# A change to a kernel

A Trainium2 kernel in raw Bass. Each change is traced through the code before it is run; then its result is given, and at the end why.

## The inputs

The reference program's inputs, by name, type and shape:

~~~text
L0_attn_hidden_states: float32 [2, 2048, 128]
L0_attn_rel_pos: float32 [1]
L0_attn_Wq: float32 [128, 128]
L0_attn_Wk: float32 [128, 128]
L0_attn_Wv: float32 [128, 128]
L0_attn_Wo: float32 [128, 128]
L0_ffn_Wg: float32 [128, 8]
L0_ffn_W1: float32 [8, 128, 256]
L0_ffn_W2: float32 [8, 256, 128]
~~~

## The kernel

This version passes the check below. Parts that the changes do not touch are left out, as marked.

~~~python
from contextlib import ExitStack
import concourse.bass as bass
from concourse import mybir
F32 = mybir.dt.float32
F32R = mybir.dt.float32r
U32 = mybir.dt.uint32
ALU = mybir.AluOpType
ACT = mybir.ActivationFunctionType
AX_X = mybir.AxisListType.X
P = 128
HEADS = 8
DH = P // HEADS
CHUNK = 64
PAIRS = HEADS // 2
PW = 2 * DH
TILE = 512
GROUPS = TILE // P
CHUNKS = TILE // CHUNK
TILES = 8
BATCHES = 2
PER_BATCH = TILES // BATCHES
EXPERTS = 8
TOP = 2
HIDDEN = 256
HALVES = HIDDEN // P
LN_EPS = 1e-5
TOP_EPS = 1e-8
PARTS = 4
PER_PART = EXPERTS // PARTS
DMA = 16
AHEAD = 1
X_RING = 6
XT_RING = 3
X2T_RING = 3
STAT_RING = 4
LAG = 3
SHARED_FROM = 6
C_CENTER = 0
C_FIRST = C_CENTER + P
C_EVEN = C_FIRST
C_ODD = C_EVEN + 1
C_IDENT = C_ODD + 1
C_DQ = C_IDENT + P
C_DK = C_DQ + CHUNK
C_DECAY = C_DK + P
C_SECOND = C_DECAY + HEADS * CHUNK
C_SMASK = C_SECOND
C_SDECAY = C_SMASK + PW
C_IOTA = C_SDECAY + PW * (CHUNKS + 1)
C_ALL = C_IOTA + EXPERTS
def place(s):
    return (s % BATCHES) * PER_BATCH + s // BATCHES
def buffers(s):
    return 1 if s == 1 else 0
def before(s):
    return 0 if s < 2 else 1 if s == 2 else s
def build(nc, x, x_tr, wq, wk, wv, wo, wg, w1, w2, constants, scratch, out):
    x_t = x.rearrange("b (t g p) d -> (b t) p g d", g=GROUPS, p=P)
    out_t = out.rearrange("b (t g p) d -> (b t) p g d", g=GROUPS, p=P)
    row = EXPERTS * TILE
    with ExitStack() as ctx:
        def sb(name, shape, dt=F32):
            return ctx.enter_context(nc.sbuf_tensor(name, shape, dt))
        def sem(name):
            return ctx.enter_context(nc.semaphore(name))
# ... lines 66 to 71 left out
        w2_hi, w2_lo = (sb(n, [P, EXPERTS * HALVES, P], F32R) for n in ("w2_hi", "w2_lo"))
        x_all = sb("x_all", [P, X_RING, GROUPS, P])
        x_t_in = sb("x_t_in", [P, XT_RING, TILE])
        minus_half = sb("minus_half", [P, GROUPS])
        half = sb("half", [P, GROUPS * TOP])
# ... lines 77 to 88 left out
        def two(name, width, where):
            at = taken[where]
            taken[where] = at + width
            return sb(name, [P, width])[:], (act_place if where == "act" else scale_place)[:, at:at + width]
# ... lines 93 to 101 left out
        update = sb("update", [P, BATCHES, PW, CHUNKS + 1])
        state = sb("state", [P, BATCHES, PW, CHUNKS + 1])
        x_hi = sb("x_hi", [P, X2T_RING, TILE], F32R)
        x_lo = sb("x_lo", [P, X2T_RING, TILE], F32R)
        top = sb("top", [P, GROUPS])
        logit_sum = sb("logit_sum", [P, GROUPS, EXPERTS])
# ... lines 108 to 119 left out
        spread = sb("spread", [P, GROUPS, TOP, EXPERTS])
        combine_r = sb("combine_r", [P, EXPERTS, GROUPS])
        combine_t = sb("combine_t", [EXPERTS * GROUPS, P])
        late = scale[:, 1].rearrange("p e t -> p (e t)")
        w1_in = late[:, 0:EXPERTS * HIDDEN].rearrange("p (e h) -> p e h", h=HIDDEN)
        w2_in = late[:, EXPERTS * HIDDEN:2 * EXPERTS * HIDDEN].rearrange("p (n d) -> p n d", d=P)
        y_t = sb("y_t", [P, GROUPS, P])
        out_sb = sb("out_sb", [P, GROUPS, P])
        zeros = sb("zeros", [P, P])
        table_load = sb("table_load", [P, 1])
        h_ps = ctx.enter_context(nc.psum_tensor("h_ps", [P, 2, HALVES, TILE], F32))
        y_ps = ctx.enter_context(nc.psum_tensor("y_ps", [P, TILE], F32))
        bank = [ctx.enter_context(nc.psum_tensor(f"bank{i}", [P, TILE], F32)) for i in range(3)]
        b0 = (bank[0][:], h_ps[:, 0, 0])
        b1 = (bank[1][:], h_ps[:, 0, 1])
        b2 = (bank[2][:], h_ps[:, 1, 0])
        late_bank = bank[1][:]
        center_bank = (y_ps[:], h_ps[:, 1, 1])
        def v_bank(s):
            return b1[buffers(s)] if s < 2 else b2[0]
        def score_bank(s, pair):
            return (b0, b1, b2, b0)[pair][buffers(s)]
        def chunk_bank(s, c):
            return (b1, b2)[c][buffers(s)]
        def root_bank(s):
            return y_ps[:] if s == 0 else b0[0]
        def sum_bank(f):
            return b2[0] if f == TILES - 2 else y_ps[:]
        ident = cst[:, C_IDENT:C_IDENT + P]
        first_loaded, second_loaded = sem("first_loaded"), sem("second_loaded")
        center_loaded, w_center_done, w_center_ready = sem("center_loaded"), sem("w_center_done"), sem("w_center_ready")
        w1_loaded, w2_loaded, wg_loaded = sem("w1_loaded"), sem("w2_loaded"), sem("wg_loaded")
        piece_done, piece_whole, piece_low = sem("piece_done"), sem("piece_whole"), sem("piece_low")
        w2_high, w2_low = sem("w2_high"), sem("w2_low")
        zeroed, exponents_set, spare_zeroed = sem("zeroed"), sem("exponents_set"), sem("spare_zeroed")
        x_loaded = [sem(f"x_loaded{i}") for i in range(X_RING)]
        x_t_loaded = [sem(f"x_t_loaded{i}") for i in range(XT_RING)]
        norm_step = [sem(f"norm_step{i}") for i in range(2)]
        variance_ready = [sem(f"variance_ready{i}") for i in range(2)]
        rstd_ready = [sem(f"rstd_ready{i}") for i in range(2)]
        precision_ready = sem("precision_ready")
        q_done, k_done, v_done, kt_done = sem("q_done"), sem("k_done"), sem("v_done"), sem("kt_done")
        q_m_ready, q_d_ready, k_t_ready = sem("q_m_ready"), sem("q_d_ready"), sem("k_t_ready")
        k_d_ready, v_z_ready = sem("k_d_ready"), sem("v_z_ready")
        qk_done, attn_ready = sem("qk_done"), sem("attn_ready")
        u_done, update_ready, state_ready = sem("u_done"), sem("update_ready"), sem("state_ready")
        av_done, o_t_ready, wo_done, x2_ready = sem("av_done"), sem("o_t_ready"), sem("wo_done"), sem("x2_ready")
        t2_done, x_hi_ready, x_lo_ready = sem("t2_done"), sem("x_hi_ready"), sem("x_lo_ready")
        router_done, logit_sum_ready, top_ready, shifted_ready, logits_ready, expd_ready = (
            sem("router_done"), sem("logit_sum_ready"), sem("top_ready"), sem("shifted_ready"), sem("logits_ready"),
            sem("expd_ready"))
        choose_step, share_ready, root_ready, spread_ready = (
            sem("choose_step"), sem("share_ready"), sem("root_ready"), sem("spread_ready"))
        combine_ready, root_t_done, root_t_ready, root_stored = (
            sem("combine_ready"), sem("root_t_done"), sem("root_t_ready"), sem("root_stored"))
        scale_loaded = [[sem(f"scale_loaded{i}{j}") for j in range(PARTS)] for i in range(2)]
        h_done, act_s_ready, act_hi_ready, act_f_ready = (
            sem("h_done"), sem("act_s_ready"), sem("act_hi_ready"), sem("act_f_ready"))
        pool_low_ready, dve_low_ready = sem("pool_low_ready"), sem("dve_low_ready")
        y_done = sem("y_done")
        y_t_ready, yt_done, out_ready, out_stored = sem("y_t_ready"), sem("yt_done"), sem("out_ready"), sem("out_stored")
        NORM_STEPS = 2
        CHOOSE_STEPS = 9
        PIECES = 1 + EXPERTS // 2
        UNITS = TILES * EXPERTS
        def chunk_of(ap, c):
            return ap[..., CHUNK * c:CHUNK * (c + 1)]
        def by_expert(ap):
            return ap.unsqueeze(2).to_broadcast([P, GROUPS, EXPERTS])
        def dve_lows(u):
            return max(0, u + 1 - SHARED_FROM * EXPERTS)
        def pool_lows(u):
            return HALVES * (u + 1) - dve_lows(u)
        block = ctx.enter_context(nc.Block())
        @block.sync
        def _(sp):
            def load(s):
                if s >= X_RING:
                    sp.wait_ge(out_ready, s - X_RING + 1)
                sp.dma_start(x_all[:, s % X_RING], x_t[place(s)]).then_inc(x_loaded[s % X_RING], DMA)
            def load_transposed(s):
                if s >= XT_RING:
                    sp.wait_ge(v_done, s - XT_RING + 1)
                sp.dma_start(x_t_in[:, s % XT_RING], x_tr[place(s)]).then_inc(x_t_loaded[s % XT_RING], DMA)
            def scales(s):
                sp.wait_ge(root_t_ready, s + 1)
                if s >= 2:
                    for j in range(PARTS):
                        sp.wait_ge(scale_loaded[s % 2][j], DMA * (s // 2))
                sp.dma_start(scratch[s % 2].rearrange("(r p) -> r p", p=P), combine_t[:]).then_inc(root_stored, DMA)
                sp.wait_ge(root_stored, DMA * (s + 1))
                if s == 0:
                    sp.wait_ge(av_done, 2)
                elif s == 1:
                    sp.wait_ge(piece_low, PIECES)
                    sp.wait_ge(w2_low, 4)
                for j in range(PARTS):
                    if s >= 2:
                        sp.wait_ge(act_s_ready, EXPERTS * (s - 2) + PER_PART * (j + 1))
                    part = slice(j * row // PARTS, (j + 1) * row // PARTS)
                    sp.dma_start(scale[:, s % 2].rearrange("p e n -> p (e n)")[:, part],
                                 scratch[s % 2, part].partition_broadcast(P)).then_inc(scale_loaded[s % 2][j], DMA)
            def store(s):
                sp.wait_ge(out_ready, s + 1)
                sp.dma_start(out_t[place(s)], out_sb[:]).then_inc(out_stored, DMA)
            sp.dma_start(cst[:, C_CENTER:C_FIRST], constants[:, C_CENTER:C_FIRST]).then_inc(center_loaded, DMA)
            for n, w in enumerate((wq, wk, wv)):
                sp.dma_start(w_attn[:, n], w).then_inc(center_loaded, DMA)
            load_transposed(0)
            load(0)
            sp.dma_start(cst[:, C_FIRST:C_SECOND], constants[:, C_FIRST:C_SECOND]).then_inc(first_loaded, DMA)
            load_transposed(1)
            load(1)
            sp.dma_start(cst[:, C_SECOND:], constants[:, C_SECOND:]).then_inc(second_loaded, DMA)
            sp.dma_start(w_attn[:, 3], wo).then_inc(second_loaded, DMA)
            sp.dma_start(wg_in[:], wg).then_inc(wg_loaded, DMA)
            sp.dma_start(w1_in, w1.rearrange("e d h -> d e h")).then_inc(w1_loaded, DMA)
            sp.dma_start(w2_in, w2.rearrange("e (n h) d -> h (e n) d", h=P)).then_inc(w2_loaded, DMA)
            load_transposed(2)
            for s in range(2, AHEAD + 3):
                load(s)
            load_transposed(3)
            scales(0)
            for f in range(TILES):
                if f >= 2:
                    store(f - 2)
                if f + 4 < TILES:
                    load(f + 4)
                    load_transposed(f + 4)
                if f + 1 < TILES:
                    scales(f + 1)
            store(TILES - 2)
            store(TILES - 1)
            sp.wait_ge(out_stored, DMA * TILES)
        @block.tensor
        def _(pe):
            def keep_warm(n):
                for _ in range(n):
                    pe.matmul(y_ps[:, 0:P], zeros[:], zeros[:], start=True, stop=True)
            def w1_product(f, e):
                u = EXPERTS * f + e
                if u == 0:
                    pe.wait_ge(piece_low, PIECES)
                    pe.wait_ge(x_hi_ready, 1)
                    pe.wait_ge(x_lo_ready, 1)
                    pe.wait_ge(o_t_ready, 2)
                elif u >= 2:
                    if e == 0:
                        pe.wait_ge(x_hi_ready, f + 1)
                        pe.wait_ge(x_lo_ready, f + 1)
                    pe.wait_ge(act_s_ready, u - 1)
                for n in range(HALVES):
                    cols = slice(n * P, (n + 1) * P)
                    h = h_ps[:, u % 2, n]
                    pe.matmul(h, w1_lo[:, e, cols], x_hi[:, f % X2T_RING], start=True, stop=False)
                    pe.matmul(h, w1_hi[:, e, cols], x_lo[:, f % X2T_RING], start=False, stop=False)
                    last = pe.matmul(h, w1_hi[:, e, cols], x_hi[:, f % X2T_RING], start=False, stop=True)
                last.then_inc(h_done, 1)
            def w2_product(u):
                f, e, r = u // EXPERTS, u % EXPERTS, u % 4
                if u == 0:
                    pe.wait_ge(w2_high, 1)
                    pe.wait_ge(w2_low, 4)
                    pe.wait_ge(root_t_ready, 1)
                elif e == 0 and f < TILES - 2:
                    pe.wait_ge(y_t_ready, f)
                elif e == 0:
                    pe.wait_ge(y_t_ready, f - 1)
                    pe.wait_ge(o_t_ready, TILES)
                y = sum_bank(f)
                pe.wait_ge(act_hi_ready, u + 1)
                for n in range(HALVES):
                    pe.matmul(y, w2_lo[:, HALVES * e + n], act_hi[:, r, n], start=(e == 0 and n == 0), stop=False)
                    pe.matmul(y, w2_hi[:, HALVES * e + n], act_hi[:, r, n], start=False, stop=False)
                pe.wait_ge(pool_low_ready, pool_lows(u))
                if dve_lows(u):
                    pe.wait_ge(dve_low_ready, dve_lows(u))
                for n in range(HALVES):
                    last = pe.matmul(y, w2_hi[:, HALVES * e + n], act_lo[:, r, n], start=False,
                                     stop=(e == EXPERTS - 1 and n == HALVES - 1))
                last.then_inc(y_done, 1)
            def center_attention():
                pe.wait_ge(center_loaded, 4 * DMA)
                pe.matmul(b1[0][:, 0:3 * P], cst[:, C_CENTER:C_CENTER + P], w_attn[:, 0:3].rearrange("p n d -> p (n d)"),
                          start=True, stop=True).then_inc(w_center_done, 1)
            def center_piece(i):
                if i == 0:
                    pe.wait_ge(wg_loaded, DMA)
                elif i == 1:
                    pe.wait_ge(w1_loaded, DMA)
                if i >= 2:
                    pe.wait_ge(piece_whole, i - 1)
                whole = wg_in[:] if i == 0 else w1_in[:, 2 * i - 2:2 * i].rearrange("p e h -> p (e h)")
                pe.matmul(center_bank[i % 2][:, 0:whole.shape[1]], cst[:, C_CENTER:C_CENTER + P], whole,
                          start=True, stop=True).then_inc(piece_done, 1)
            def project_qk(s):
                b = buffers(s)
                if s == 0:
                    pe.wait_ge(w_center_ready, 1)
                pe.wait_ge(x_t_loaded[s % XT_RING], DMA * (s // XT_RING + 1))
                if before(s):
                    pe.wait_ge(o_t_ready, before(s))
                if s == 3:
                    pe.wait_ge(root_t_ready, 2)
                elif s >= 4:
                    pe.wait_ge(out_ready, s - 3)
                pe.matmul(b2[b], w_center[:, 0], x_t_in[:, s % XT_RING], start=True, stop=True).then_inc(q_done, 1)
                pe.matmul(b0[b], w_center[:, 1], x_t_in[:, s % XT_RING], start=True, stop=True).then_inc(k_done, 1)
            def project_v(s):
                b = buffers(s)
                if s >= 2:
                    pe.wait_ge(q_d_ready, s + 1)
                for g in range(GROUPS):
                    last = pe.matmul(v_bank(s)[:, P * g:P * (g + 1)], x_t_in[:, s % XT_RING, P * g:P * (g + 1)],
                                     w_center[:, 2], start=True, stop=True)
                last.then_inc(v_done, 1)
            def transpose_k(s):
                b = buffers(s)
                if s == 0:
                    pe.wait_ge(first_loaded, DMA)
                pe.wait_ge(k_t_ready, s + 1)
                for g in range(GROUPS):
                    last = pe.transpose(b0[b][:, P * g:P * (g + 1)], k_t[b][:, P * g:P * (g + 1)], ident)
                last.then_inc(kt_done, 1)
            def scores(s, pairs):
# ... lines 345 to 376 left out
            def outputs_within(s):
                b = buffers(s)
                pe.wait_ge(attn_ready, PAIRS * (s + 1))
                pe.wait_ge(update_ready, 2 * (s + 1))
                for g in range(GROUPS):
                    for j in range(2):
                        for pair in range(PAIRS):
                            for c in range(2):
                                rows = slice(CHUNK * c, CHUNK * (c + 1))
                                pe.matmul(chunk_bank(s, c)[PW * pair:PW * (pair + 1), CHUNK * g:CHUNK * (g + 1)],
                                          v_z[b][rows, PAIRS * g + pair, 2 * j:2 * j + 2], attn[b][rows, pair, g, j],
                                          start=(g == 0 and j == 0), stop=False, skip_group_check=True)
            def outputs_before(s):
                b = buffers(s)
                pe.wait_ge(state_ready, s + 1)
                for g in range(GROUPS):
                    for c in range(2):
                        for pair in range(PAIRS):
                            rows = slice(PW * pair, PW * (pair + 1))
                            last = pe.matmul(chunk_bank(s, c)[rows, CHUNK * g:CHUNK * (g + 1)],
                                             state[rows, s % 2, :, 2 * g + c], chunk_of(q_d[b][rows], 2 * g + c),
                                             start=False, stop=(g == GROUPS - 1), skip_group_check=True)
                last.then_inc(av_done, 1)
            def project_out(s):
                if s == 0:
                    pe.wait_ge(second_loaded, 2 * DMA)
                elif s == 1:
                    pe.wait_ge(logit_sum_ready, 1)
                pe.wait_ge(o_t_ready, s + 1)
                for g in range(GROUPS):
                    last = pe.matmul(late_bank[:, P * g:P * (g + 1)], o_t[buffers(s)][:, g], w_attn[:, 3], start=True, stop=True)
                last.then_inc(wo_done, 1)
            def transpose_x2(s):
                pe.wait_ge(x2_ready, s + 1)
                for g in range(GROUPS):
                    last = pe.transpose(late_bank[:, P * g:P * (g + 1)], x_all[:, s % X_RING, g], ident)
                last.then_inc(t2_done, 1)
            def route(s):
                r = s % X2T_RING
                pe.wait_ge(x_hi_ready, s + 1)
                pe.wait_ge(x_lo_ready, s + 1)
                if s == 0:
                    pe.wait_ge(piece_low, 1)
                parts = wg_parts[:].rearrange("p n e -> p (n e)")
                for g in range(GROUPS):
                    o = late_bank[:, 2 * EXPERTS * g:2 * EXPERTS * (g + 1)]
                    pe.matmul(o, x_lo[:, r, P * g:P * (g + 1)], parts, start=True, stop=False)
                    last = pe.matmul(o, x_hi[:, r, P * g:P * (g + 1)], parts, start=False, stop=True)
                last.then_inc(router_done, 1)
            def transpose_roots(s):
                pe.wait_ge(combine_ready, s + 1)
                if s == 0:
                    pe.wait_ge(piece_whole, PIECES)
                elif s < TILES - 1:
                    pe.wait_ge(attn_ready, PAIRS * (s + 2))
                else:
                    pe.wait_ge(out_ready, s - 2)
                pe.transpose(root_bank(s)[0:EXPERTS * GROUPS, 0:P], combine_r[:].rearrange("p e g -> p (e g)"),
                             ident).then_inc(root_t_done, 1)
            def transpose_y(f):
                pe.wait_ge(y_t_ready, f + 1)
                if f + AHEAD + 1 < TILES:
                    pe.wait_ge(root_t_ready, f + AHEAD + 2)
                else:
                    pe.wait_ge(out_ready, f)
                for g in range(GROUPS):
                    last = pe.transpose(b0[0][:, P * g:P * (g + 1)], y_t[:, g], ident)
                last.then_inc(yt_done, 1)
            def slot(f, n):
                a, p = f + AHEAD + 1, f + AHEAD
                if p < TILES:
                    if n == 0:
                        project_out(p)
                    if n == 2:
                        transpose_x2(p)
                    if n == (5 if a < TILES else 4):
                        route(p)
                    if n == (12 if a < TILES else 13):
                        transpose_roots(p)
                if a < TILES:
                    if n == 1:
                        project_qk(a)
                    if n == 3:
                        transpose_k(a)
                    if n == 4:
                        project_v(a)
                    if n == 7:
                        scores(a, (0, 1))
                    if n == 9:
                        scores(a, (2, 3))
                    if n == 11:
                        state_updates(a)
                    if n == 13:
                        outputs_within(a)
                    if n == 14:
                        outputs_before(a)
                if f >= 1 and n == 14:
                    transpose_y(f - 1)
            pe.wait_ge(zeroed, 1)
            keep_warm(8)
            center_attention()
            project_qk(0)
            project_v(0)
            transpose_k(0)
# ... lines 481 to 517 left out
                    if EXPERTS * f + e >= LAG:
                        w2_product(EXPERTS * f + e - LAG)
                    if f >= 1 or e >= 4:
                        slot(f, 2 * e + 1)
            for u in range(UNITS - LAG, UNITS):
                w2_product(u)
            transpose_y(TILES - 1)
        @block.vector
        def _(dve):
            def statistics(s, which):
                r, xs = s % STAT_RING, x_all[:, s % X_RING]
                if which == 0:
                    dve.wait_ge(x_loaded[s % X_RING], DMA * (s // X_RING + 1))
                for g in range(GROUPS):
                    last = nc.vector.bn_stats(stats[:, which, r, g], xs[:, g])
                last.then_inc(norm_step[which], 1)
                dve.wait_ge(norm_step[which], NORM_STEPS * s + 1)
                for g in range(GROUPS):
                    last = nc.vector.bn_aggr(moments[:, which, r, g], stats[:, which, r, g])
                last.then_inc(norm_step[which], 1)
                dve.wait_ge(norm_step[which], NORM_STEPS * s + 2)
                if s >= STAT_RING:
                    dve.wait_ge(rstd_ready[which], s - STAT_RING + 1)
                nc.vector.tensor_scalar(variance[:, which, r], moments[:, which, r, :, 1], LN_EPS, None, ALU.add
                                        ).then_inc(variance_ready[which], 1)
                if which == 0:
                    dve.wait_ge(variance_ready[0], s + 1)
                    if s >= STAT_RING:
                        dve.wait_ge(v_z_ready, s - STAT_RING + 1)
                    nc.vector.reciprocal(precision[:, r], variance[:, 0, r]).then_inc(precision_ready, 1)
            def decay_q(s):
                b = buffers(s)
                dve.wait_ge(q_m_ready, s + 1)
                if before(s):
                    dve.wait_ge(av_done, before(s))
                nc.vector.tensor_tensor(
                    q_d[b].rearrange("p (c i) -> p c i", i=CHUNK), b2[b].rearrange("p (c i) -> p c i", i=CHUNK),
                    cst[:, C_DQ:C_DQ + CHUNK].unsqueeze(1).to_broadcast([P, CHUNKS, CHUNK]), ALU.mult
                ).then_inc(q_d_ready, 1)
            def decay_k(s):
                b = buffers(s)
                dve.wait_ge(kt_done, s + 1)
                if before(s):
                    dve.wait_ge(u_done, before(s))
                nc.vector.tensor_tensor(
                    k_d[b], b0[b].rearrange("p (g d) -> p g d", d=P),
                    cst[:, C_DK:C_DK + P].unsqueeze(1).to_broadcast([P, GROUPS, P]), ALU.mult
                ).then_inc(k_d_ready, 1)
# ... lines 566 to 587 left out
            def scan_states(s):
                r = s % 2
                dve.wait_ge(update_ready, 2 * (s + 1))
                if s >= 2:
                    dve.wait_ge(av_done, s - 1)
                nc.vector.tensor_tensor_scan(state[:, r].rearrange("p e c -> p (e c)"),
                                             cst[:, C_SDECAY:C_SDECAY + PW * (CHUNKS + 1)],
                                             update[:, r].rearrange("p e c -> p (e c)"), 0.0, ALU.mult, ALU.add
                                             ).then_inc(state_ready, 1)
            def add_attention(s):
                r, xs = s % STAT_RING, x_all[:, s % X_RING]
                dve.wait_ge(wo_done, s + 1)
                dve.wait_ge(rstd_ready[0], s + 1)
                for g in range(GROUPS):
                    last = nc.vector.scalar_tensor_tensor(
                        out=xs[:, g], in0=late_bank[:, P * g:P * (g + 1)], scalar=rstd[:, 0, r, g:g + 1],
                        in1=xs[:, g], op0=ALU.mult, op1=ALU.add)
                last.then_inc(x2_ready, 1)
                dve.wait_ge(x2_ready, s + 1)
            def low_x(s):
                r = s % X2T_RING
                dve.wait_ge(x_hi_ready, s + 1)
                nc.vector.tensor_tensor(x_lo[:, r], late_bank, x_hi[:, r].bitcast(F32), ALU.subtract
                                        ).then_inc(x_lo_ready, 1)
            def shift_logits(s):
                dve.wait_ge(router_done, s + 1)
                l_ps = late_bank[:, 0:2 * GROUPS * EXPERTS].rearrange("p (g n e) -> p g e n", n=2, e=EXPERTS)
                nc.vector.tensor_reduce(logit_sum[:], l_ps, AX_X, ALU.add).then_inc(logit_sum_ready, 1)
                dve.wait_ge(logit_sum_ready, s + 1)
                nc.vector.tensor_reduce(top[:], logit_sum[:], AX_X, ALU.max).then_inc(top_ready, 1)
                dve.wait_ge(top_ready, s + 1)
                nc.vector.tensor_tensor(shifted[:], logit_sum[:], by_expert(top[:]), ALU.subtract).then_inc(shifted_ready, 1)
                dve.wait_ge(shifted_ready, s + 1)
                dve.wait_ge(rstd_ready[1], s + 1)
                if s >= 1:
                    dve.wait_ge(expd_ready, s)
                nc.vector.tensor_tensor(logits[:], shifted[:], by_expert(rstd[:, 1, s % STAT_RING]), ALU.mult
                                        ).then_inc(logits_ready, 1)
            def choose(s):
                def chosen_step(n):
                    dve.wait_ge(choose_step, CHOOSE_STEPS * s + n)
# ... lines 629 to 631 left out
                last.then_inc(choose_step, 1)
                nc.vector.tensor_reduce(total[:], expd[:], AX_X, ALU.add).then_inc(choose_step, 1)
                chosen_step(1)
                for g in range(GROUPS):
# ... lines 636 to 638 left out
                nc.vector.scalar_tensor_tensor(out=denom[:, 0], in0=total[:], scalar=TOP_EPS, in1=best[:, :, 0],
                                               op0=ALU.mult, op1=ALU.add).then_inc(choose_step, 1)
                chosen_step(3)
                nc.vector.tensor_copy(best_f[:], best_at[:, :, 0:TOP]).then_inc(choose_step, 1)
                chosen_step(4)
                nc.vector.tensor_tensor(denom[:, 1], denom[:, 0], best[:, :, 1], ALU.add).then_inc(choose_step, 1)
                iota = cst[:, C_IOTA:C_IOTA + EXPERTS].unsqueeze(1).to_broadcast([P, GROUPS * TOP, EXPERTS])
                chosen_step(5)
# ... lines 647 to 658 left out
            def spread_roots(s):
# ... lines 660 to 668 left out
                nc.vector.tensor_tensor(combine_r[:].rearrange("p e g -> p g e"), spread[:, :, 0], spread[:, :, 1],
                                        ALU.add).then_inc(combine_ready, 1)
            def scale_h(f, e):
                u = EXPERTS * f + e
                if e % PER_PART == 0:
                    dve.wait_ge(scale_loaded[f % 2][e // PER_PART], DMA * (f // 2 + 1))
                dve.wait_ge(h_done, u + 1)
                if u == 0:
                    dve.wait_ge(wo_done, 2)
                if u >= 2:
                    dve.wait_ge(act_f_ready, u - 1)
                nc.vector.scalar_tensor_tensor(
                    out=act_s[:, u % 2], in0=h_ps[:, u % 2], scalar=0.0,
                    in1=scale[:, f % 2, e].unsqueeze(1).to_broadcast([P, HALVES, TILE]),
                    op0=ALU.max, op1=ALU.mult).then_inc(act_s_ready, 1)
            def low(u):
                if u < SHARED_FROM * EXPERTS:
                    return
                dve.wait_ge(act_f_ready, u + 1)
                dve.wait_ge(y_done, u - 3)
                nc.vector.tensor_tensor(act_lo[:, u % 4, 1], act_f[:, u % 2, 1], act_hi[:, u % 4, 1].bitcast(F32),
                                        ALU.subtract).then_inc(dve_low_ready, 1)
            def add_experts(f):
                dve.wait_ge(yt_done, f + 1)
                if f >= 1:
                    dve.wait_ge(out_stored, DMA * f)
                nc.vector.tensor_tensor(out_sb[:], b0[0].rearrange("p (g d) -> p g d", d=P), x_all[:, f % X_RING],
                                        ALU.add).then_inc(out_ready, 1)
            nc.vector.memset(zeros[:], 0.0).then_inc(zeroed, 1)
            nc.vector.memset(v_flat[0], 0.0).then_inc(zeroed, 1)
            nc.vector.memset(update[:], 0.0).then_inc(zeroed, 1)
            dve.wait_ge(zeroed, 3)
            statistics(0, 0)
            dve.wait_ge(first_loaded, DMA)
# ... lines 703 to 730 left out
            for f in range(TILES):
                a, p, u = f + AHEAD + 1, f + AHEAD, EXPERTS * f
                scale_h(f, 0)
                low(u - 1)
                if f >= 1 and p < TILES:
                    add_attention(p)
                scale_h(f, 1)
                low(u)
                if f >= 1 and a < TILES:
                    decay_q(a)
                if f >= 1 and p < TILES:
                    low_x(p)
                    statistics(p, 1)
                scale_h(f, 2)
                low(u + 1)
                if f >= 1 and a < TILES:
                    decay_k(a)
                if p < TILES <= a:
                    shift_logits(p)
                scale_h(f, 3)
                low(u + 2)
                if f >= 1 and a < TILES:
                    shift_logits(p)
                    decay_scores(a, (0, 1))
# ... lines 755 to 769 left out
                scale_h(f, 6)
                low(u + 5)
                if a + 1 < TILES:
                    statistics(a + 1, 0)
                scale_h(f, 7)
                low(u + 6)
                if f >= 1:
                    add_experts(f - 1)
            low(UNITS - 1)
            add_experts(TILES - 1)
        @block.scalar
        def _(act):
            def copy_centered():
                act.wait_ge(w_center_done, 1)
                nc.scalar.copy(w_center[:].rearrange("p n d -> p (n d)"), b1[0][:, 0:3 * P]).then_inc(w_center_ready, 1)
            def high_piece(i):
                act.wait_ge(piece_done, i + 1)
                hi, whole = ((wg_parts[:, 0], wg_in[:]) if i == 0 else
                             (w[:, 2 * i - 2:2 * i].rearrange("p e h -> p (e h)") for w in (w1_hi, w1_in)))
                nc.scalar.copy(hi, center_bank[i % 2][:, 0:hi.shape[1]])
                nc.scalar.copy(whole, center_bank[i % 2][:, 0:hi.shape[1]]).then_inc(piece_whole, 1)
            def high_second():
                act.wait_ge(w2_loaded, DMA)
                nc.scalar.copy(w2_hi[:], w2_in).then_inc(w2_high, 1)
            def mask_q(s):
                b = buffers(s)
                act.wait_ge(q_done, s + 1)
                if before(s):
                    act.wait_ge(qk_done, 2 * before(s))
                nc.scalar.activation(q_m[b][:, 0], b2[b], ACT.Copy, scale=cst[:, C_EVEN:C_EVEN + 1])
                nc.scalar.activation(q_m[b][:, 1], b2[b], ACT.Copy, scale=cst[:, C_ODD:C_ODD + 1]).then_inc(q_m_ready, 1)
            def copy_k(s):
                act.wait_ge(k_done, s + 1)
                nc.scalar.copy(k_t[buffers(s)], b0[buffers(s)]).then_inc(k_t_ready, 1)
            def copy_v(s):
                b = buffers(s)
                act.wait_ge(v_done, s + 1)
                act.wait_ge(precision_ready, s + 1)
                if s == 1:
                    act.wait_ge(spare_zeroed, 1)
                if before(s):
                    act.wait_ge(av_done, before(s))
                for g in range(GROUPS):
                    last = nc.scalar.activation(v_z[b][:, PAIRS * g:PAIRS * (g + 1), ::3],
                                                v_bank(s)[:, P * g:P * (g + 1)].rearrange("p (n h d) -> p n h d", h=2, d=DH),
                                                ACT.Copy, scale=precision[:, s % STAT_RING, g:g + 1])
                last.then_inc(v_z_ready, 1)
            def copy_o(s):
                b = buffers(s)
                act.wait_ge(av_done, s + 1)
                if before(s):
                    act.wait_ge(wo_done, before(s))
                for c in range(2):
                    last = nc.scalar.copy(o_t[b][:, :, c],
                                          chunk_bank(s, c)[:, 0:TILE // 2].rearrange("p (g i) -> p g i", i=CHUNK))
                last.then_inc(o_t_ready, 1)
            def high_x(s):
                act.wait_ge(t2_done, s + 1)
                if s >= X2T_RING:
                    act.wait_ge(h_done, EXPERTS * (s - X2T_RING + 1))
                nc.scalar.copy(x_hi[:, s % X2T_RING], late_bank).then_inc(x_hi_ready, 1)
            def exponentiate(s):
                act.wait_ge(logits_ready, s + 1)
                if s >= 1:
                    act.wait_ge(choose_step, CHOOSE_STEPS * s)
                nc.scalar.activation(expd[:], logits[:], ACT.Exp).then_inc(expd_ready, 1)
            def copy_roots(s):
                act.wait_ge(root_t_done, s + 1)
                if s >= 1:
                    act.wait_ge(root_stored, DMA * s)
                nc.scalar.copy(combine_t[:], root_bank(s)[0:EXPERTS * GROUPS, 0:P]).then_inc(root_t_ready, 1)
            def square_high(u):
                act.wait_ge(act_s_ready, u + 1)
                if u >= 4:
                    act.wait_ge(y_done, u - 3)
                nc.scalar.activation(act_hi[:, u % 4], act_s[:, u % 2], ACT.Square).then_inc(act_hi_ready, 1)
            def square_whole(u):
                if u >= 2:
                    act.wait_ge(pool_low_ready, pool_lows(u - 2))
                    if dve_lows(u - 2):
                        act.wait_ge(dve_low_ready, dve_lows(u - 2))
                nc.scalar.activation(act_f[:, u % 2], act_s[:, u % 2], ACT.Square).then_inc(act_f_ready, 1)
            def square(u):
                square_high(u)
                square_whole(u)
            def copy_y(f):
                act.wait_ge(y_done, EXPERTS * (f + 1))
                if f >= 1:
                    act.wait_ge(yt_done, f)
                nc.scalar.copy(y_t[:].rearrange("p g n -> p (g n)"), sum_bank(f)).then_inc(y_t_ready, 1)
            act.wait_ge(zeroed, 1)
            nc.scalar.activation(table_load[:], zeros[:, 0:1], ACT.Exp)
            act.wait_ge(zeroed, 3)
            copy_centered()
            act.wait_ge(first_loaded, DMA)
            mask_q(0)
# ... lines 866 to 869 left out
            copy_v(1)
            high_piece(0)
            high_piece(1)
            copy_o(0)
            high_piece(2)
            high_x(0)
            high_piece(3)
            high_piece(4)
            exponentiate(0)
            mask_q(2)
            copy_k(2)
            copy_o(1)
            copy_roots(0)
            high_second()
            high_x(1)
            copy_v(2)
            exponentiate(1)
            for f in range(TILES):
                a, p, u = f + AHEAD + 1, f + AHEAD, EXPERTS * f
                if f >= 1 and a < TILES:
                    mask_q(a)
                square(u)
                if f >= 1 and a < TILES:
                    copy_k(a)
                if f >= 1 and p < TILES:
                    high_x(p)
                square(u + 1)
                if f >= 1 and a < TILES:
                    copy_v(a)
                square_high(u + 2)
                if f >= 1:
                    copy_y(f - 1)
                square_whole(u + 2)
                if p < TILES <= a:
                    exponentiate(p)
                square(u + 3)
                if f >= 1 and a < TILES:
                    exponentiate(p)
                square(u + 4)
                square(u + 5)
                if p < TILES:
                    copy_roots(p)
                square(u + 6)
                if a < TILES:
                    copy_o(a)
                square(u + 7)
            copy_y(TILES - 1)
        @block.gpsimd
        def _(pool):
            def root_variance(s, which):
                r = s % STAT_RING
                pool.wait_ge(variance_ready[which], s + 1)
                if s >= STAT_RING:
                    pool.wait_ge((x2_ready, logits_ready)[which], s - STAT_RING + 1)
                nc.gpsimd.tensor_tensor(rstd[:, which, r], variance[:, which, r], minus_half[:], ALU.pow
                                        ).then_inc(rstd_ready[which], 1)
            def root_shares(s):
                pool.wait_ge(share_ready, s + 1)
                if s >= 1:
                    pool.wait_ge(combine_ready, s)
                nc.gpsimd.tensor_tensor(root[:].rearrange("p g n -> p (g n)"), share[:].rearrange("p g n -> p (g n)"),
                                        half[:], ALU.pow).then_inc(root_ready, 1)
            def low_piece(i):
                pool.wait_ge(piece_whole, i + 1)
                hi, lo, whole = ((wg_parts[:, 0], wg_parts[:, 1], wg_in[:]) if i == 0 else
                                 (w[:, 2 * i - 2:2 * i].rearrange("p e h -> p (e h)") for w in (w1_hi, w1_lo, w1_in)))
                nc.gpsimd.tensor_tensor(lo, whole, hi.bitcast(F32), ALU.subtract).then_inc(piece_low, 1)
            def low_second():
                pool.wait_ge(w2_high, 1)
                for i in range(4):
                    part = slice(4 * i, 4 * (i + 1))
                    nc.gpsimd.tensor_tensor(w2_lo[:, part], w2_in[:, part], w2_hi[:, part].bitcast(F32), ALU.subtract
                                            ).then_inc(w2_low, 1)
            def low(u):
                pool.wait_ge(act_f_ready, u + 1)
                if u >= 4:
                    pool.wait_ge(y_done, u - 3)
                for n in range(HALVES if u < SHARED_FROM * EXPERTS else 1):
                    nc.gpsimd.tensor_tensor(act_lo[:, u % 4, n], act_f[:, u % 2, n], act_hi[:, u % 4, n].bitcast(F32),
                                            ALU.subtract).then_inc(pool_low_ready, 1)
# ... lines 950 to 985 left out
def constant_table():
    import numpy as np
    gamma = 1.0 - np.exp2(-5.0 - np.arange(HEADS))
    i = np.arange(CHUNK)
    t = np.zeros((P, C_ALL), np.float64)
    t[:, C_CENTER:C_CENTER + P] = np.eye(P) - 1.0 / P
    t[:, C_IDENT:C_IDENT + P] = np.eye(P)
    diff = i[None, :] - i[:, None]
    decay = np.where(diff >= 0, gamma[:, None, None] ** np.maximum(diff, 0), 0.0) * DH ** -0.5
    t[:, C_DECAY:C_DECAY + HEADS * CHUNK] = np.tile(decay.transpose(1, 0, 2).reshape(CHUNK, -1), (2, 1))
    head = np.arange(P) // DH
    t[:, C_DQ:C_DQ + CHUNK] = gamma[head][:, None] ** (i[None, :] + 1) * DH ** -0.5
    t[:, C_DK:C_DK + P] = np.tile(gamma[head][None, :] ** (CHUNK - 1 - i[:, None]), (2, 1))
    t[:, C_EVEN] = head % 2 == 0
    t[:, C_ODD] = head % 2 == 1
    t[:, C_SMASK:C_SMASK + PW] = (head % 2)[:, None] == (np.arange(PW) // DH)[None, :]
    step = np.where(np.arange(CHUNKS + 1) > 0, gamma[head][:, None] ** CHUNK, 0.0)
    t[:, C_SDECAY:C_SDECAY + PW * (CHUNKS + 1)] = np.tile(step, (1, PW))
    t[:, C_IOTA:C_IOTA + EXPERTS] = np.arange(EXPERTS)
    return t.astype(np.float32)
def kernel(**inputs):
    import numpy as np
    import concourse.bacc as bacc
    from concourse.bass_utils import run_bass_kernel_spmd
    nc = bacc.Bacc("TRN2", target_bir_lowering=False, num_devices=1)
    names = {"x": "L0_attn_hidden_states", "wq": "L0_attn_Wq", "wk": "L0_attn_Wk", "wv": "L0_attn_Wv",
             "wo": "L0_attn_Wo", "wg": "L0_ffn_Wg", "w1": "L0_ffn_W1", "w2": "L0_ffn_W2"}
    arrays = {k: np.ascontiguousarray(inputs[n]) for k, n in names.items()}
    arrays["x_tr"] = np.ascontiguousarray(arrays["x"].reshape(TILES, TILE, P).transpose(0, 2, 1))
    arrays["constants"] = constant_table()
    args = {k: nc.dram_tensor(k, a.shape, F32, kind="ExternalInput").ap() for k, a in arrays.items()}
    scratch = nc.dram_tensor("scratch", (2, EXPERTS * TILE), F32, kind="Internal").ap()
    out = nc.dram_tensor("out", arrays["x"].shape, F32, kind="ExternalOutput").ap()
    build(nc, scratch=scratch, out=out, **args)
    result = run_bass_kernel_spmd(nc, [arrays], core_ids=[0])
    return result.results[0]["out"]
~~~

## The check

Each version is built for the chip and then run in the instruction-level simulator with its race detector on. The run must end, and the outputs must be finite and agree with the reference within bounds. A version can fail by a data race, a semaphore race, a deadlock, NaN or inf, wrong values, a read of memory that it has not written, or a refusal by the build. The simulator fills memory that was never written with NaN and refuses most reads of bytes that still belong to an earlier tile.

## Change 1, to the kernel above

~~~diff
--- before.py
+++ after.py
@@ -56,7 +56,6 @@
     return 0 if s < 2 else 1 if s == 2 else s
 def build(nc, x, x_tr, wq, wk, wv, wo, wg, w1, w2, constants, scratch, out):
     x_t = x.rearrange("b (t g p) d -> (b t) p g d", g=GROUPS, p=P)
-    out_t = out.rearrange("b (t g p) d -> (b t) p g d", g=GROUPS, p=P)
     row = EXPERTS * TILE
     with ExitStack() as ctx:
         def sb(name, shape, dt=F32):
@@ -123,8 +122,8 @@
         late = scale[:, 1].rearrange("p e t -> p (e t)")
         w1_in = late[:, 0:EXPERTS * HIDDEN].rearrange("p (e h) -> p e h", h=HIDDEN)
         w2_in = late[:, EXPERTS * HIDDEN:2 * EXPERTS * HIDDEN].rearrange("p (n d) -> p n d", d=P)
-        y_t = sb("y_t", [P, GROUPS, P])
-        out_sb = sb("out_sb", [P, GROUPS, P])
+        x2_t = sb("x2_t", [P, X2T_RING, TILE])
+        out_sb = sb("out_sb", [P, TILE])
         zeros = sb("zeros", [P, P])
         table_load = sb("table_load", [P, 1])
         h_ps = ctx.enter_context(nc.psum_tensor("h_ps", [P, 2, HALVES, TILE], F32))
@@ -165,6 +164,7 @@
         u_done, update_ready, state_ready = sem("u_done"), sem("update_ready"), sem("state_ready")
         av_done, o_t_ready, wo_done, x2_ready = sem("av_done"), sem("o_t_ready"), sem("wo_done"), sem("x2_ready")
         t2_done, x_hi_ready, x_lo_ready = sem("t2_done"), sem("x_hi_ready"), sem("x_lo_ready")
+        x2_t_ready = sem("x2_t_ready")
         router_done, logit_sum_ready, top_ready, shifted_ready, logits_ready, expd_ready = (
             sem("router_done"), sem("logit_sum_ready"), sem("top_ready"), sem("shifted_ready"), sem("logits_ready"),
             sem("expd_ready"))
@@ -177,7 +177,7 @@
             sem("h_done"), sem("act_s_ready"), sem("act_hi_ready"), sem("act_f_ready"))
         pool_low_ready, dve_low_ready = sem("pool_low_ready"), sem("dve_low_ready")
         y_done = sem("y_done")
-        y_t_ready, yt_done, out_ready, out_stored = sem("y_t_ready"), sem("yt_done"), sem("out_ready"), sem("out_stored")
+        out_ready, out_stored = sem("out_ready"), sem("out_stored")
         NORM_STEPS = 2
         CHOOSE_STEPS = 9
         PIECES = 1 + EXPERTS // 2
@@ -195,7 +195,8 @@
         def _(sp):
             def load(s):
                 if s >= X_RING:
-                    sp.wait_ge(out_ready, s - X_RING + 1)
+                    sp.wait_ge(t2_done, s - X_RING + 1)
+                    sp.wait_ge(norm_step[1], NORM_STEPS * (s - X_RING) + 1)
                 sp.dma_start(x_all[:, s % X_RING], x_t[place(s)]).then_inc(x_loaded[s % X_RING], DMA)
             def load_transposed(s):
                 if s >= XT_RING:
@@ -221,7 +222,7 @@
                                  scratch[s % 2, part].partition_broadcast(P)).then_inc(scale_loaded[s % 2][j], DMA)
             def store(s):
                 sp.wait_ge(out_ready, s + 1)
-                sp.dma_start(out_t[place(s)], out_sb[:]).then_inc(out_stored, DMA)
+                sp.dma_start(out[place(s)], out_sb[:]).then_inc(out_stored, DMA)
             sp.dma_start(cst[:, C_CENTER:C_FIRST], constants[:, C_CENTER:C_FIRST]).then_inc(center_loaded, DMA)
             for n, w in enumerate((wq, wk, wv)):
                 sp.dma_start(w_attn[:, n], w).then_inc(center_loaded, DMA)
@@ -282,9 +283,9 @@
                     pe.wait_ge(w2_low, 4)
                     pe.wait_ge(root_t_ready, 1)
                 elif e == 0 and f < TILES - 2:
-                    pe.wait_ge(y_t_ready, f)
+                    pe.wait_ge(out_ready, f)
                 elif e == 0:
-                    pe.wait_ge(y_t_ready, f - 1)
+                    pe.wait_ge(out_ready, f - 1)
                     pe.wait_ge(o_t_ready, TILES)
                 y = sum_bank(f)
                 pe.wait_ge(act_hi_ready, u + 1)
@@ -319,10 +320,8 @@
                 pe.wait_ge(x_t_loaded[s % XT_RING], DMA * (s // XT_RING + 1))
                 if before(s):
                     pe.wait_ge(o_t_ready, before(s))
-                if s == 3:
-                    pe.wait_ge(root_t_ready, 2)
-                elif s >= 4:
-                    pe.wait_ge(out_ready, s - 3)
+                if s >= 3:
+                    pe.wait_ge(root_t_ready, s - 1)
                 pe.matmul(b2[b], w_center[:, 0], x_t_in[:, s % XT_RING], start=True, stop=True).then_inc(q_done, 1)
                 pe.matmul(b0[b], w_center[:, 1], x_t_in[:, s % XT_RING], start=True, stop=True).then_inc(k_done, 1)
             def project_v(s):
@@ -415,6 +414,7 @@
                 r = s % X2T_RING
                 pe.wait_ge(x_hi_ready, s + 1)
                 pe.wait_ge(x_lo_ready, s + 1)
+                pe.wait_ge(x2_t_ready, s + 1)
                 if s == 0:
                     pe.wait_ge(piece_low, 1)
                 parts = wg_parts[:].rearrange("p n e -> p (n e)")
@@ -430,18 +430,9 @@
                 elif s < TILES - 1:
                     pe.wait_ge(attn_ready, PAIRS * (s + 2))
                 else:
-                    pe.wait_ge(out_ready, s - 2)
+                    pe.wait_ge(root_t_ready, s)
                 pe.transpose(root_bank(s)[0:EXPERTS * GROUPS, 0:P], combine_r[:].rearrange("p e g -> p (e g)"),
                              ident).then_inc(root_t_done, 1)
-            def transpose_y(f):
-                pe.wait_ge(y_t_ready, f + 1)
-                if f + AHEAD + 1 < TILES:
-                    pe.wait_ge(root_t_ready, f + AHEAD + 2)
-                else:
-                    pe.wait_ge(out_ready, f)
-                for g in range(GROUPS):
-                    last = pe.transpose(b0[0][:, P * g:P * (g + 1)], y_t[:, g], ident)
-                last.then_inc(yt_done, 1)
             def slot(f, n):
                 a, p = f + AHEAD + 1, f + AHEAD
                 if p < TILES:
@@ -470,8 +461,6 @@
                         outputs_within(a)
                     if n == 14:
                         outputs_before(a)
-                if f >= 1 and n == 14:
-                    transpose_y(f - 1)
             pe.wait_ge(zeroed, 1)
             keep_warm(8)
             center_attention()
@@ -521,7 +510,6 @@
                         slot(f, 2 * e + 1)
             for u in range(UNITS - LAG, UNITS):
                 w2_product(u)
-            transpose_y(TILES - 1)
         @block.vector
         def _(dve):
             def statistics(s, which):
@@ -689,11 +677,11 @@
                 nc.vector.tensor_tensor(act_lo[:, u % 4, 1], act_f[:, u % 2, 1], act_hi[:, u % 4, 1].bitcast(F32),
                                         ALU.subtract).then_inc(dve_low_ready, 1)
             def add_experts(f):
-                dve.wait_ge(yt_done, f + 1)
+                dve.wait_ge(y_done, EXPERTS * (f + 1))
+                dve.wait_ge(x2_t_ready, f + 1)
                 if f >= 1:
                     dve.wait_ge(out_stored, DMA * f)
-                nc.vector.tensor_tensor(out_sb[:], b0[0].rearrange("p (g d) -> p g d", d=P), x_all[:, f % X_RING],
-                                        ALU.add).then_inc(out_ready, 1)
+                nc.vector.tensor_tensor(out_sb[:], sum_bank(f), x2_t[:, f % X2T_RING], ALU.add).then_inc(out_ready, 1)
             nc.vector.memset(zeros[:], 0.0).then_inc(zeroed, 1)
             nc.vector.memset(v_flat[0], 0.0).then_inc(zeroed, 1)
             nc.vector.memset(update[:], 0.0).then_inc(zeroed, 1)
@@ -745,6 +733,8 @@
                 low(u + 1)
                 if f >= 1 and a < TILES:
                     decay_k(a)
+                if f >= 1:
+                    add_experts(f - 1)
                 if p < TILES <= a:
                     shift_logits(p)
                 scale_h(f, 3)
@@ -773,8 +763,6 @@
                     statistics(a + 1, 0)
                 scale_h(f, 7)
                 low(u + 6)
-                if f >= 1:
-                    add_experts(f - 1)
             low(UNITS - 1)
             add_experts(TILES - 1)
         @block.scalar
@@ -828,6 +816,9 @@
                 if s >= X2T_RING:
                     act.wait_ge(h_done, EXPERTS * (s - X2T_RING + 1))
                 nc.scalar.copy(x_hi[:, s % X2T_RING], late_bank).then_inc(x_hi_ready, 1)
+                if s >= X2T_RING:
+                    act.wait_ge(out_ready, s - X2T_RING + 1)
+                nc.scalar.copy(x2_t[:, s % X2T_RING], late_bank).then_inc(x2_t_ready, 1)
             def exponentiate(s):
                 act.wait_ge(logits_ready, s + 1)
                 if s >= 1:
@@ -852,11 +843,6 @@
             def square(u):
                 square_high(u)
                 square_whole(u)
-            def copy_y(f):
-                act.wait_ge(y_done, EXPERTS * (f + 1))
-                if f >= 1:
-                    act.wait_ge(yt_done, f)
-                nc.scalar.copy(y_t[:].rearrange("p g n -> p (g n)"), sum_bank(f)).then_inc(y_t_ready, 1)
             act.wait_ge(zeroed, 1)
             nc.scalar.activation(table_load[:], zeros[:, 0:1], ACT.Exp)
             act.wait_ge(zeroed, 3)
@@ -896,10 +882,7 @@
                 square(u + 1)
                 if f >= 1 and a < TILES:
                     copy_v(a)
-                square_high(u + 2)
-                if f >= 1:
-                    copy_y(f - 1)
-                square_whole(u + 2)
+                square(u + 2)
                 if p < TILES <= a:
                     exponentiate(p)
                 square(u + 3)
@@ -913,7 +896,6 @@
                 if a < TILES:
                     copy_o(a)
                 square(u + 7)
-            copy_y(TILES - 1)
         @block.gpsimd
         def _(pool):
             def root_variance(s, which):
@@ -1015,7 +997,7 @@
     arrays["constants"] = constant_table()
     args = {k: nc.dram_tensor(k, a.shape, F32, kind="ExternalInput").ap() for k, a in arrays.items()}
     scratch = nc.dram_tensor("scratch", (2, EXPERTS * TILE), F32, kind="Internal").ap()
-    out = nc.dram_tensor("out", arrays["x"].shape, F32, kind="ExternalOutput").ap()
+    out = nc.dram_tensor("out", (TILES, P, TILE), F32, kind="ExternalOutput").ap()
     build(nc, scratch=scratch, out=out, **args)
     result = run_bass_kernel_spmd(nc, [arrays], core_ids=[0])
-    return result.results[0]["out"]
+    return np.ascontiguousarray(result.results[0]["out"].transpose(0, 2, 1)).reshape(arrays["x"].shape)
~~~

### Trace

1. The diff in order.
- `out_t` goes; `out` becomes `(TILES, P, TILE)`; the host transposes it back.
- `y_t` is replaced by `x2_t` [P, 3, 512]; `out_sb` becomes [P, 512]; semaphore `x2_t_ready` arrives, `y_t_ready` and `yt_done` go.
- `load(s)`, s >= 6: the `out_ready` wait becomes `t2_done` and `norm_step[1]`.
- `w2_product`, e == 0: `y_t_ready` becomes `out_ready`.
- `project_qk`, s >= 3: `root_t_ready >= s - 1`.
- `route` also waits `x2_t_ready`; `transpose_roots(7)` waits `root_t_ready >= 7`.
- `transpose_y` and `copy_y` go.
- `add_experts` reads `sum_bank(f)` and `x2_t`, and moves to after `decay_k` in the next trip.
- `high_x` gains a second ACT copy out of `late_bank`.

2. Layout. `late_bank` after `transpose_x2` has feature d on the partition and token 128*g+p in the column. `sum_bank(f)` is w2 [h, d] against act [h, token], so also [d, token], with token order from `x_hi`. `out[place(s)]` is [128, 512], equal to `out_sb[:]`. The host's `transpose(0, 2, 1)` gives (8, 512, 128) in the batch-tile order from which `x_tr` is made. The values are right.

3. Does `load` overwrite a row still in use? The slot's accesses are `statistics(s,0)`, `add_attention`, `transpose_x2` and `statistics(s,1)`. For s = 6, `t2_done >= 1` covers tile 0's transposes, and with them its `x2_ready`. `norm_step[1] >= 1` is reached by the last `bn_stats` of tile 0, which is the last read of `x_all`. For s = 7 the values are 2 and 3. The old final reader, `add_experts`, no longer touches `x_all`. Closed.

4. Sum banks. For f = 1, `w2_product(8)` waits `out_ready >= 1`, so `add_experts(0)` has read `y_ps`. For f = 5 the value is 5. For f = 6 the bank is b2[0], guarded by `o_t_ready >= 8`, whose `copy_o(7)` is the bank's last reader. For f = 7, `out_ready >= 6` means `add_experts(5)` has released `y_ps`. Each reuse follows its reader.

5. b0[0] without `transpose_y`. `project_qk(3)` waits `root_t_ready >= 2`, i.e. `copy_roots(1)`; `project_qk(7)` waits 6, i.e. `copy_roots(5)`, the latest earlier root in that bank. `transpose_roots(7)` waits 7, so `copy_roots(6)` is done; the scores of tile 7 were already waited for by `transpose_roots(6)` with `attn_ready >= 32`. Closed.

6. Can the moved `add_experts(f - 1)` deadlock? It waits `y_done >= 8f`, raised by `w2_product(8f - 1)`, issued by PE at e = 2. DVE has by then issued `scale_h(f,2)` and `low(u + 1)`, so for f = 7 `low(55)` is already issued and `dve_low_ready` can reach 8. `decay_k(a)` needs `transpose_k(a)` from n = 3, ahead of e = 2. PE blocks on `out_ready >= f` only at `w2_product(8f)`, e = 3, after the product DVE needs. `out_stored >= 16*(f - 1)` needs `store(f - 2)`, whose `out_ready` came in trip f - 1; the `scales(f)` ahead of it on SP needs only roots and `act_s` of earlier trips. The position of `w1_product` in the PE loop is left out, but DVE consumes it in the same order as before. No cycle shows.

7. `x2_t` ring. `high_x(s)` for s = 3 waits `out_ready >= 1`, so slot 0 has been read by `add_experts(0)`; s = 7 waits 5, so `add_experts(4)` has read slot 1. These are earlier DVE trips (`high_x(p)` in trip f needs `add_experts(f - 2)`, issued in trip f - 1). `add_experts` waits `x2_t_ready >= f + 1`, so the first read follows the write. Its operands are one fp32 PSUM input, one SBUF input and an SBUF output, which DVE may take. The net growth is 4 KiB per partition; the total cannot be formed from the printed lines.

8. `late_bank` and the added ACT instruction. ACT runs:
`nc.scalar.copy(x_hi[:, s % X2T_RING], late_bank).then_inc(x_hi_ready, 1)`
and then
`nc.scalar.copy(x2_t[:, s % X2T_RING], late_bank).then_inc(x2_t_ready, 1)`.
PE's overwrite by `route(s)` waits both `x2_t_ready` and `x_lo_ready`, so write against read is ordered. What else uses the bank in that window? `low_x(s)` on DVE does `dve.wait_ge(x_hi_ready, s + 1)` and then
`nc.vector.tensor_tensor(x_lo[:, r], late_bank, x_hi[:, r].bitcast(F32), ALU.subtract)`.
The same increment that ends ACT's first copy frees DVE's read, and ACT's next instruction reads the same bank.

9. Does anything order these two? At s = 0, ACT has no further wait before the `x2_t` copy; DVE waits only `x_hi_ready >= 1`, never `x2_t_ready`; ACT never waits `x_lo_ready`. At s = 4, ACT's extra wait is `out_ready >= 2`, long met; DVE again waits only `x_hi_ready >= 5`. At s = 7 it is the same with 5 and 8. Both read all 512 columns on all 128 partitions of bank 1, in all four quadrants.

10. Are two reads harmless? The Trainium skill's PSUM page says that two different engines on one bank and quadrant at once raise a collision, ScalarE read with VectorE read included, and that colliding readers mostly get wrong data. Before the change, `low_x` began only when ACT's sole read had finished. The kernel guards the like elsewhere: `decay_q` waits `q_m_ready`, although it reads b2 and not `q_m`, which keeps DVE's read behind both `mask_q` reads. The new pair has no such wait.

11. Weighing. Layout, ring reuse, sum banks and the moved add close on printed waits. The remaining fault is the unordered pair of reads of `late_bank` by ACT (`x2_t` copy) and DVE (`low_x`), met first at tile 0 and again at every tile. Both are released by one `x_hi_ready` increment, so overlap is the expected schedule. The forecast is a PSUM bank conflict; the remaining doubt is whether a pair of reads is reported.

Verdict before the run: it fails with a data race (chance of passing: 27 in 100).

### Result

The version failed with a data race.

~~~text
PsumBankConflict: PSUM bank conflict (core 0): DVE READ(bank1) and the earlier Activation READ(bank1) both use PSUM bank 6, partitions 0-31, and nothing orders them: the earlier instruction is Activation instruction #26 and engine DVE is only synchronized with Activation instructions through #25.
Prior Instruction I-4035 : ACT TensorCopy out=[dt.float32@x2_t_set:[[1536, 128], [1, 512]]] in=[dt.float32@bank1_set:[[512, 128], [1, 512]]]  update:S[x2_t_ready]++1
Current Instruction I-2985 : DVE TensorTensor wait:S[x_hi_ready]>=1 out=[dt.float32r@x_lo_set:[[1536, 128], [1, 512]]] in=[dt.float32@bank1_set:[[512, 128], [1, 512]], dt.float32@x_hi_set:[[1536, 128], [1, 512]]] op=AluOpType.subtract  update:S[x_lo_ready]++1
~~~

## Trying a fix

Step 9 found this pair: Activation #26 is the `x2_t` copy, and DVE, released by `x_hi_ready>=1`, knows Activation only through #25. Both read bank 6 (`bank1`). `low_x` must also wait for `x2_t_ready`, which `route` already does; no other printed reader of that window lacks it.

~~~diff
--- before.py
+++ after.py
@@ -596,4 +596,5 @@
                 r = s % X2T_RING
                 dve.wait_ge(x_hi_ready, s + 1)
+                dve.wait_ge(x2_t_ready, s + 1)
                 nc.vector.tensor_tensor(x_lo[:, r], late_bank, x_hi[:, r].bitcast(F32), ALU.subtract
                                         ).then_inc(x_lo_ready, 1)
~~~

`low_x(s)` now follows both ACT reads at every tile. The new wait closes no cycle: in trip f the `x2_t` copy of tile f + 1 needs `out_ready >= f - 1`, given by `add_experts(f - 2)` in trip f - 1, ahead of `low_x` on DVE. No buffer or increment is added. The doubt left is a fault behind the first one, in the moved `add_experts` or in left-out lines; a pass is likely. Chance of passing: 88 in 100.

The patched version passed the check.

The run confirms that one added wait closes the pair and that no second fault that the check finds was hidden behind it; the patched version was not run on a chip. This is a cure: `low_x` now follows both ACT reads at every tile. It gives up any overlap of `low_x` with the `x2_t` copy, whose `out_ready` wait it inherits from tile 3 on. Raising `x_hi_ready` on the second copy instead is another place to mend, untested.

## Why change 1 failed

The rule is that no two engines may use one PSUM bank and quadrant unordered, reads included. The check's message shows it, and so does the Trainium skill's PSUM page, which measured ScalarE and VectorE reads colliding on trn2, raising an error and mostly returning wrong data, so overlapping reads would be a real fault on a chip, too. Before the change `x_hi_ready` marked the end of ACT's only read in this window. This kernel on a chip: not run.

The trace in hindsight. The forecast was right, and steps 8 to 10 decided it. Step 11 is wrong in one detail: the `x_hi_ready` increment releases DVE alone, while ACT's `x2_t` copy waits for no such count and simply comes next on ACT. The result settles the doubt in step 11: a pair of reads is reported, first at tile 0. Step 6 left the place of `w1_product` in the PE loop open, and step 7 left the SBUF total unformed. The patched version keeps both as they were and passed, so neither was a fault there.

To carry over. When a second read of a PSUM bank is added behind the instruction whose increment releases another engine's read of that bank, check that a wait orders the two reads; on one bank and quadrant reads collide too.
